# A change to a kernel

A Trainium2 kernel in raw Bass. Each change is traced through the code before it is run; then its result is given, and at the end why.

## The inputs

From the reference program:

~~~python
kernel_name = 'mk_vit_tower_cls_d4_tok_img768_r4_af86bf'
~~~

The reference program's inputs, by name, type and shape:

~~~text
x: float32 [64, 64, 64, 3]
cls_tok: float32 [1, 1, 192]
L0_tok_W: float32 [768, 192]
L0_tok_b: float32 [192]
L0_tok_pos_emb: float32 [16, 192]
L0_attn_qkv_w: float32 [576, 192]
L0_attn_qkv_b: float32 [576]
L0_attn_proj_w: float32 [192, 192]
L0_attn_proj_b: float32 [192]
L0_attn_q_norm_w: float32 [16]
L0_attn_k_norm_w: float32 [16]
L0_ffn_norm1_w: float32 [192]
L0_ffn_w_qkv: float32 [192, 1152]
L0_ffn_w_out: float32 [768, 192]
L0_ffn_norm2_w: float32 [192]
L0_ffn_w_router: float32 [192, 16]
L0_ffn_w_gate_up: float32 [16, 192, 768]
L0_ffn_w_down: float32 [16, 384, 192]
L1_attn_A_real: float32 [192, 64]
L1_attn_A_imag: float32 [192, 64]
L1_attn_B_mat: float32 [192, 64]
L1_attn_C_mat: float32 [192, 64]
L1_attn_log_delta: float32 [192]
L1_ffn_w1: float32 [768, 192]
L1_ffn_b1: float32 [768]
L1_ffn_alpha_w1: float32 [768]
L1_ffn_alpha_a1: float32 [192]
L1_ffn_w2: float32 [192, 768]
L1_ffn_b2: float32 [192]
L1_ffn_alpha_w2: float32 [192]
L1_ffn_alpha_a2: float32 [768]
L2_attn_qkv_w: float32 [576, 192]
L2_attn_qkv_b: float32 [576]
L2_attn_qkv_B: float32 [576, 192]
L2_attn_proj_w: float32 [192, 192]
L2_attn_proj_b: float32 [192]
L2_attn_proj_B: float32 [192, 192]
L2_ffn_moe0_W1: float32 [192, 768]
L2_ffn_moe0_b1: float32 [768]
L2_ffn_moe0_W2: float32 [768, 192]
L2_ffn_moe0_b2: float32 [192]
L2_ffn_A1_W: float32 [5, 192, 768]
L2_ffn_A1_b: float32 [5, 768]
L2_ffn_A2_W: float32 [5, 768, 192]
L2_ffn_A2_b: float32 [5, 192]
L2_ffn_G_W: float32 [6, 192, 2]
L2_ffn_mids: int32 [64]
L3_attn_sp_w: float32 [16, 192]
L3_attn_sp_b: float32 [16]
L3_attn_in_w: float32 [576, 192]
L3_attn_in_b: float32 [576]
L3_attn_out_w: float32 [192, 192]
L3_attn_out_b: float32 [192]
L3_attn_qw: float32 []
L3_ffn_Wg: float32 [192, 4]
L3_ffn_bg: float32 [4]
L3_ffn_W1: float32 [4, 192, 768]
L3_ffn_b1: float32 [4, 768]
L3_ffn_W2: float32 [4, 768, 192]
L3_ffn_b2: float32 [4, 192]
~~~

## The kernel

This version passes the check below. Parts that the changes do not touch are left out, as marked.

~~~python
from contextlib import ExitStack
import numpy as np
import concourse.bass as bass
from concourse import mybir
from concourse.alu_op_type import AluOpType as ALU
F32 = mybir.dt.float32
BF16 = mybir.dt.bfloat16
I32 = mybir.dt.int32
U32 = mybir.dt.uint32
ACT = mybir.ActivationFunctionType
AX_X = mybir.AxisListType.X
B = 64
NP = 16
N = NP + 1
T = B * N
D = 192
HD = 96
HN = 12
HW = 16
HH = HN // 2
NC = 4
IC = B // NC
CW = IC * N
GI = 8
GPC = IC // GI
NG = B // GI
GW = GI * N
SLOT = 32
# ... lines 29 to 46 left out
class Env:
# ... lines 48 to 59 left out
    def idle_products(self, n, bank, width=512):
        for _ in range(n):
            self.nc.tensor.matmul(self.ps[bank][:, 0:width], self.ident, self.con[:, 0:width], start=True, stop=True)
# ... lines 63 to 75 left out
def cols(env, name):
    a, n = COLS[name]
    return env.vec[:, a:a + n]
def chunk(ap3, c):
    return ap3[:, :, c * CW:(c + 1) * CW]
class Norm:
    def __init__(self, env, name, x, done, counts, var_banks=(1,) * NC, left=0):
        self.env, self.x, self.done, self.counts, self.var_banks = env, x, done, counts, list(var_banks)
# ... lines 84 to 92 left out
    def mean(self, pe, c):
# ... lines 94 to 101 left out
        nc, env = self.env.nc, self.env
# ... lines 103 to 105 left out
    def centre(self, dve, c):
        nc, env = self.env.nc, self.env
        dve.wait_ge(self.mean_ready, c + 1)
        nc.vector.tensor_tensor(chunk(self.x, c), chunk(env.h, c), env.ps[self.mean_bank][0:HD, None, 0:CW].broadcast_to([HD, 2, CW]),
                                ALU.subtract).then_inc(self.centred, 1)
    def square(self, act, c):
        nc, env = self.env.nc, self.env
        act.wait_ge(self.centred, c + 1)
        if c >= 2:
            act.wait_ge(self.var_ready, c - 1)
        nc.scalar.activation(env.sq[:, c % 2], chunk(self.x, c), ACT.Square).then_inc(self.squared, 1)
    def var(self, pe, c):
        nc, env = self.env.nc, self.env
# ... lines 119 to 126 left out
    def rstd(self, act, c):
        nc, env = self.env.nc, self.env
        act.wait_ge(self.var_ready, c + 1)
        if c >= 2:
            act.wait_ge(self.ready, c - 1)
        nc.scalar.activation(env.rs[:, c % 2], env.ps[self.var_banks[c]][0:HD, 0:CW], ACT.Ln, bias=env.ln_eps[0:HD, :]).then_inc(self.log_var, 1)
        act.wait_ge(self.log_var, c + 1)
        nc.scalar.activation(env.rs[:, c % 2], env.rs[:, c % 2], ACT.Exp, scale=-0.5).then_inc(self.rstd_ready, 1)
    def scale(self, dve, c):
        nc, env = self.env.nc, self.env
        dve.wait_ge(self.rstd_ready, c + 1)
        nc.vector.tensor_tensor(chunk(self.x, c), chunk(self.x, c), env.rs[:, c % 2, None, :].broadcast_to([HD, 2, CW]),
                                ALU.mult).then_inc(self.ready, 1)
    def overlapped(self, first, second, engine, start, stop=NC, begun=False):
# ... lines 141 to 146 left out
class Weights:
    def __init__(self, env, region, name, dram):
        self.env, self.region, self.name, self.dram = env, region, name, dram
        self.allocate()
    def sb(self, n, shape, dt=F32):
        return self.region.enter_context(self.env.nc.sbuf_tensor(f"{self.name}_{n}", shape, dt))
# ... lines 153 to 245 left out
class Response:
    def __init__(self, env, region, dram):
        nc = env.nc
        def sb(n, shape):
            return region.enter_context(nc.sbuf_tensor("response_" + n, shape, F32))
        self.env, self.prm_dram, self.steps = env, dram["prm"], 0
# ... lines 252 to 357 left out
    def sum_up(self, dve):
        dve.wait_ge(self.ready, 1)
        self.env.nc.vector.reduce_sum(self.env.taps[:], self.y[:], AX_X)
def stage_tokens(env, patches, w, pos, response, ahead=()):
    nc = env.nc
    with ExitStack() as ctx:
# ... lines 364 to 371 left out
        ln = Norm(env, "tok_ln", env.x, placed, [2 * (c + 1) for c in range(NC)], var_banks=(1, 2, 3, 1), left=1)
# ... lines 373 to 418 left out
        def _(dve):
# ... lines 420 to 425 left out
            for c in range(NC):
                for m in range(2):
                    dve.wait_ge(embedded, 2 * c + m + 1)
                    src = env.ps[2 * c + m][0:HD, 0:IC * NP].rearrange("p (i n) -> p i n", n=NP)
# ... lines 430 to 452 left out
def stage_narrow_attention(env, name, weights, rms=False, quantum=False, response=None, ahead=(), before=None, left=0, first_rms=None, router=None):
    nc = env.nc
    x, ps = env.x, env.ps
    HP = HN + 1 if quantum else HN
    with ExitStack() as ctx:
# ... lines 458 to 470 left out
        pt = sb("pt", [N * HH, 2, 4, 128])
# ... lines 472 to 474 left out
        ct = sb("ct", [128, 2, 2, D])
# ... lines 476 to 478 left out
        xt_ready, xt_taken = sem("xt_ready"), sem("xt_taken")
        qk_evicted, k_spread = sem("qk_evicted"), [sem("k0_spread"), sem("k1_spread")]
        vt_zero, v_padded, v_taken, v_written, v_in = sem("vt_zero"), sem("v_padded"), sem("v_taken"), sem("v_written"), [sem("v0_in"), sem("v1_in")]
        qk_ready = qk_evicted
        if rms:
            rsq = sb("rsq", [HD, 2, CW])
            rrs = sb("rrs", [HD, 2, CW])
            head_sq, head_ms, head_log, head_rstd, head_scaled = (
                sem(n) for n in ("head_squared", "head_ms", "head_log", "head_rstd", "head_scaled"))
            qk_ready = head_scaled
        if quantum:
# ... lines 490 to 496 left out
            gated_b = sb("gated_b", [HD, 2, 2])
            gated_mask = sb("gated_mask", [128, 4])
            tiny = sb("tiny", [128, 2])
            (s_proj, s_taken, s_squared, s_norm, s_factor, s_scaled, ov_squared, fid_ready, spread, qt_ready, qt_moved, gate_step) = (
                sem(n) for n in (
                    "s_proj", "s_taken", "s_squared", "s_norm", "s_factor", "s_scaled", "overlap_squared", "fidelity_ready",
# ... lines 503 to 508 stand in the diff
        ln = Norm(env, name + "_ln", x, added, [2 * (c + 1) for c in range(NC)], var_banks=(0,) * NC, left=left)
        L = NC - 1
        if first_rms is not None:
            first_rms.bank, first_rms.ready_src = ps[3], ln.ready
        carried = range(before.kept, NC) if before is not None else ()
# ... lines 514 to 516 left out
        NT = 4
        @block.sync
        def _(sp):
            def write_values(c):
                rows = v_rows[c, 0:2 * CW].rearrange("(a t) d -> t a d", a=2)
                for u in range(2):
                    sp.wait_ge(v_taken, 2 * c + 1)
                    sp.dma_start(rows[128 * u:128 * (u + 1)], vtok[:, c % 2, u * D:(u + 1) * D].rearrange("p (a d) -> p a d", a=2)).then_inc(v_written, 16)
                for a in range(2):
                    sp.wait_ge(v_taken, 2 * c + 2)
                    sp.dma_start(rows[256:CW, a], vtok[SLOT * (a + 1) - (CW - 256):SLOT * (a + 1), c % 2, 2 * D:2 * D + HD]).then_inc(v_written, 16)
            def read_values(c):
# ... lines 529 to 531 left out
                else:
                    sp.wait_ge(ctx_ready, GPC * (c - 1))
                for h in range(HH):
                    sp.dma_start(vt_rows[h::HH, c % 2, :, h * HW:(h + 1) * HW],
                                 bass.AP(v_rows.tensor, c * (2 * CW + 1) * HD + h * HW, [[HD, N + 1], [N * HD, 2 * IC], [1, HW]])).then_inc(v_in[c % 2], 16)
# ... lines 537 to 548 left out
        def _(pe):
# ... lines 550 to 558 left out
            def project_k(c):
                for m in range(2):
# ... lines 561 to 568 stand in the diff
                if c in carried:
                    pe.wait_ge(before.ready, c + 1)
# ... lines 571 to 579 stand in the diff
                        nc.tensor.matmul(v_bank[:, u * D:(u + 1) * D], tokens, wqkv[:, a, 2 * D:3 * D], start=a == 0, stop=a == 1)
                for a in range(2):
                    tokens = chunk(x, c)[:, a, CW - SLOT:CW]
                    for m in range(2):
                        last = nc.tensor.matmul(v_bank[SLOT * m:SLOT * (m + 1), 2 * D:2 * D + HD], tokens,
                                                wqkv[:, a, 2 * D + m * HD:2 * D + (m + 1) * HD], start=a == 0, stop=a == 1)
                last.then_inc(v_proj, 1)
            def states():
                for m in range(2):
                    for a in range(2):
                        for c in range(NC):
                            last = nc.tensor.matmul(ps[4 + m][SLOT * c:SLOT * (c + 1), 0:CW], wsp[:, a, m * SLOT:(m + 1) * SLOT],
                                                    chunk(x, c)[:, a], start=a == 0, stop=a == 1)
                    last.then_inc(s_proj, 1)
            def state_norms():
                pe.wait_ge(s_taken, 2)
                pe.wait_ge(s_squared, 1)
# ... lines 597 to 609 stand in the diff
                for a in range(2):
                    pe.wait_ge(k_spread[a], c + 1)
                if g >= 2:
                    pe.wait_ge(shifted, g - 1)
# ... lines 614 to 616 left out
                for i in range(GI):
                    i16 = (g % GPC) * GI + i
                    for a in range(2):
                        o = (i // 4) * HN * N + a * HH * N
                        last = nc.tensor.matmul(bank[SLOT * (i % 4):SLOT * (i % 4 + 1), o:o + HH * N],
# ... lines 622 to 628 stand in the diff
                    o = 2 * HN * N + (i // 4) * 2 * N
                    last = nc.tensor.matmul(bank[SLOT * (i % 4):SLOT * (i % 4 + 1), o:o + 2 * N],
                                            st[SLOT * c:SLOT * (c + 1), 0, i16 * N:i16 * N + SLOT], st[SLOT * c:SLOT * (c + 1), :, i16 * N:(i16 + 1) * N],
                                            start=True, stop=True)
                last.then_inc(scored, 1)
# ... lines 634 to 640 stand in the diff
                        last = nc.tensor.transpose(ps[6][0:4 * N, (2 * f + a) * HD:(2 * f + a + 1) * HD],
                                                   x[:, a, o:o + 4 * N], env.ident[0:HD, 0:HD])
# ... lines 643 to 656 stand in the diff
                c = g // GPC
# ... lines 658 to 671 stand in the diff
            def turn_fidelities(c):
                pe.wait_ge(spread, 2 * GPC * (c + 1))
                if c:
                    pe.wait_ge(ln.log_var, c)
                for g in range(GPC):
                    for f in range(2):
                        o = (2 * g + f) * 128
                        last = nc.tensor.transpose(ps[0][0:4 * N, o:o + QR],
                                                   px[0:QR, g, f].rearrange("p i k -> p (i k)"), env.ident[0:QR, 0:QR])
# ... lines 681 to 694 stand in the diff
                pe.wait_ge(ctx_evicted, 2 * GPC * (c + 1))
                for m in range(2):
# ... lines 697 to 705 left out
                    if quantum:
                        pe.wait_ge(qt_moved, c + 1)
                        pe.wait_ge(xt_taken, GPC * (c + 1))
                    for f in range(2 * GPC if quantum else 0):
                        last = nc.tensor.matmul(to[0:HD, f * 4 * N:(f + 1) * 4 * N], xt[:, f // 2, f % 2, m],
                                                qt[:, f // 2, f % 2].rearrange("p (i n) -> p i n", n=SLOT)[:, :, 0:N],
                                                start=False, stop=f == 2 * GPC - 1)
                    last.then_inc(o_proj, 1)
# ... lines 714 to 792 stand in the diff
                if router is None:
                    env.idle_products(1, 2)
                else:
                    pe.wait_ge(router.small_in, 48)
                    pe.wait_ge(ln.ready, L)
# ... lines 798 to 804 left out
        def _(act):
            pre = name
            def take(c, t):
# ... lines 808 to 810 left out
                if c >= 2:
                    if is_k:
                        act.wait_ge(k_spread[m], c - 1)
                    else:
                        act.wait_ge(scored, GPC * (c - 1))
                dst = (k if is_k else q)[:, c % 2, m, 0:CW]
                bias = cols(env, pre + ("_kb" if is_k else "_qb"))[0:HD, m:m + 1]
                nc.scalar.activation(dst, ps[2 + m][0:HD, 0:CW], ACT.Identity, bias=bias).then_inc(qk_evicted, 1)
                if rms:
                    act.wait_ge(qk_evicted, n + 1)
                    if n >= 2:
                        act.wait_ge(head_ms, n - 1)
                    nc.scalar.activation(rsq[:, n % 2], dst, ACT.Square).then_inc(head_sq, 1)
            def take_states():
                for m in range(2):
                    act.wait_ge(s_proj, m + 1)
                    nc.scalar.activation(st[:, m, 0:CW], ps[4 + m][:, 0:CW], ACT.Identity,
                                         bias=cols(env, name + ("_spb", "_spbx")[m])).then_inc(s_taken, 1)
                act.wait_ge(s_taken, 1)
                nc.scalar.activation(ssq[:], st[:, 0, 0:CW], ACT.Square).then_inc(s_squared, 1)
            def take_norms(n):
# ... lines 832 to 838 left out
            def square_overlaps(g):
# ... lines 840 to 842 left out
                nc.scalar.activation(osq[:, g % 2].rearrange("p f e k -> p (f e k)"), ps[4 + g % 2][:, 2 * HN * N:2 * HN * N + 4 * N],
                                     ACT.Square, scale=HW ** 0.25).then_inc(ov_squared, 1)
            def head_rms(t):
# ... lines 846 to 852 stand in the diff
                act.wait_ge(v_proj, c + 1)
                if c >= 2:
                    act.wait_ge(v_written, 64 * (c - 1))
                nc.scalar.activation(vtok[:, c % 2, 0:2 * D], v_bank[:, 0:2 * D], ACT.Copy).then_inc(v_taken, 1)
                nc.scalar.activation(vtok[0:64, c % 2, 2 * D:2 * D + HD], v_bank[0:64, 2 * D:2 * D + HD], ACT.Copy).then_inc(v_taken, 1)
            def take_inputs(g):
                act.wait_ge(xt_ready, g + 1)
                if g >= 2:
                    act.wait_ge(o_proj, 2 * (g // GPC))
                nc.scalar.activation(xt[:, g % 2].rearrange("p f a d -> p (f a d)"), ps[6][0:4 * N, 0:4 * HD],
                                     ACT.Copy).then_inc(xt_taken, 1)
            def exponent(g):
                act.wait_ge(shifted, g + 1)
                nc.scalar.activation(p[:, g % 2], p[:, g % 2], ACT.Exp, scale=HW ** -0.5).then_inc(expd, 1)
            def take_weights(g):
# ... lines 868 to 874 stand in the diff
                    act.wait_ge(o_proj, 2 * c)
                nc.scalar.activation(qt[:, :, :, 0:QR], ps[0][0:4 * N, :].rearrange("p (g f q) -> p g f q", g=GPC, f=2)[:, :, :, 0:QR],
                                     ACT.Copy).then_inc(qt_moved, 1)
            def take_context(g):
                c = g // GPC
                act.wait_ge(ct_turned, g + 1)
                if c >= 2:
                    act.wait_ge(o_proj, 2 * (c - 1))
# ... lines 883 to 889 stand in the diff
            if quantum:
                act.wait_ge(gate_in, 16)
                nc.scalar.activation(gate[:, 0:1], gate[:, 0:1], ACT.Exp, scale=-1.0).then_inc(gate_step, 1)
# ... lines 893 to 977 stand in the diff
        @block.gpsimd
# ... lines 979 to 989 left out
        def _(dve):
            V = nc.vector
            def head_scale(c, t):
                n, m = NT * c + t, t % 2
                dst = (k if t < 2 else q)[:, c % 2, m, 0:CW]
                dve.wait_ge(head_rstd, n + 1)
                wcol = cols(env, name + ("_kn" if t < 2 else "_qn"))[0:HD, 0:1]
                V.scalar_tensor_tensor(dst, dst, wcol, rrs[:, n % 2], ALU.mult, ALU.mult).then_inc(head_scaled, 1)
            def spread_keys(c, a):
                dve.wait_ge(qk_ready, NT * c + a + 1)
                if c >= 2:
                    dve.wait_ge(scored, GPC * (c - 1))
                V.tensor_tensor(kx[:, c % 2, a].rearrange("p i (k h) -> p i k h", h=HH),
                                k[:, c % 2, a].rearrange("p (i k) -> p i k", k=N)[:, :, :, None].broadcast_to([HD, IC, N, HH]),
                                env.head_mask[:, None, None, :].broadcast_to([HD, IC, N, HH]), ALU.mult).then_inc(k_spread[a], 1)
            def add(c):
                for m in range(2):
                    dve.wait_ge(o_proj, 2 * c + m + 1)
                    hc = chunk(env.h, c)[:, m]
                    V.scalar_tensor_tensor(hc, ps[1 - m][0:HD, 0:CW], ob[:, m:m + 1], hc,
                                           ALU.add, ALU.add).then_inc(added, 1)
            def shift(g):
# ... lines 1012 to 1028 left out
                V.tensor_tensor(pg, ps[4 + g % 2][:, 0:PC].rearrange("p (j k h) -> p j k h", j=4, h=HH),
                                mx[:, g % 2, 0:4 * HH].rearrange("p (j h) -> p j h", h=HH)[:, :, None, :].broadcast_to([128, 4, N, HH]),
                                ALU.subtract).then_inc(shifted, 1)
            def total(g):
                dve.wait_ge(expd, g + 1)
                V.reduce_sum(sm[:, g % 2, 0:4 * HH].rearrange("p (j h) -> p j h", h=HH),
                             p[:, g % 2, 0:PC].rearrange("p (j k h) -> p j h k", j=4, h=HH), AX_X).then_inc(summed, 1)
                if quantum:
                    V.reduce_sum(sm[:, g % 2, 4 * HH:], p[:, g % 2, PC:].rearrange("p (f k) -> p f k", k=N), AX_X).then_inc(summed, 1)
# ... lines 1038 to 1040 left out
                if quantum:
                    if g >= 2:
                        dve.wait_ge(qt_ready, g // GPC)
                    for f in range(2):
                        V.scalar_tensor_tensor(px[:, g % 2, f], p[:, g % 2, None, PC + f * N:PC + (f + 1) * N].broadcast_to([128, 4, N]),
                                               sm[:, g % 2, 4 * HH + f:4 * HH + f + 1], gated_mask[:, :, None].broadcast_to([128, 4, N]),
                                               ALU.mult, ALU.mult).then_inc(spread, 1)
            def scale_context(g):
                dve.wait_ge(ctx_ready, g + 1)
# ... lines 1050 to 1056 stand in the diff
                dve.wait_ge(s_factor, 4)
                V.tensor_tensor(st[:, 0, 0:CW], st[:, 0, 0:CW], srs[:], ALU.mult).then_inc(s_scaled, 1)
                dve.wait_ge(s_taken, 2)
                V.scalar_tensor_tensor(st[:, 1, 0:CW], st[:, 1, 0:CW], env.conj[:, 0:1], srs[:], ALU.mult, ALU.mult)\
                    .then_inc(s_scaled, 1)
            if quantum:
# ... lines 1063 to 1068 left out
                V.tensor_scalar(gate[:, 1:2], gate[:, 0:1], -1.0, 1.0, ALU.mult, ALU.add).then_inc(gate_step, 1)
                dve.wait_ge(gate_step, 4)
# ... lines 1071 to 1125 stand in the diff
                ln.scale(dve, L)
        return ln
class Rms:
    def __init__(self, env, name, src, dst, w, bank, ready_src=None, per_chunk=1, early=False):
        self.bank = env.ps[bank]
        new_sem = env.handed_sem if early else env.sem
        self.env, self.src, self.dst, self.w, self.ready_src, self.per_chunk = env, src, dst, w, ready_src, per_chunk
# ... lines 1133 to 1137 left out
    def square(self, act, c):
        nc, env = self.env.nc, self.env
        if self.ready_src is not None:
            act.wait_ge(self.ready_src, self.per_chunk * (c + 1))
        if c >= 2:
            act.wait_ge(self.mean_ready, c - 1)
        nc.scalar.activation(self.sq[:, c % 2], chunk(self.src, c), ACT.Square).then_inc(self.squared, 1)
    def mean(self, pe, c):
        nc, env = self.env.nc, self.env
# ... lines 1147 to 1152 left out
    def factor(self, act, c):
        nc, env = self.env.nc, self.env
# ... lines 1155 to 1160 left out
    def scale(self, dve, c):
        nc = self.env.nc
        dve.wait_ge(self.factor_ready, c + 1)
        for a in range(2):
            nc.vector.scalar_tensor_tensor(chunk(self.dst, c)[:, a], chunk(self.src, c)[:, a], self.w[0:HD, a:a + 1],
                                           self.rs[:, c % 2], ALU.mult, ALU.mult).then_inc(self.ready, 1)
def stage_wide_attention(env, name, weights, n1, before, router, ahead=()):
    nc = env.nc
    x, x2, ps = env.x, env.x2, env.ps
    JQ = QH // 2
    R = JQ * N
    KC = KVH * N
    KS = KVH * SLOT
    TQK = JQ + KVH
    NT = TQK + 2
    RB = 4
    with ExitStack() as ctx:
# ... lines 1178 to 1192 left out
        pt = sb("pt", [KS, 2, 2, GI, R])
# ... lines 1194 to 1196 left out
        L = NC - 1
        n1.bank, n1.ready_src = ps[0], before.ready
        before.mean_bank = before.var_banks[L] = 1
# ... lines 1200 to 1203 left out
        scored, masked, maxed, shifted, expd, summed, inverted, normed = (
# ... lines 1205 to 1217 left out
        def _(pe):
# ... lines 1219 to 1237 left out
            def scores(g):
# ... lines 1239 to 1261 left out
            def weigh(g, u):
# ... lines 1263 to 1278 left out
            def project_out(c, parts):
# ... lines 1280 to 1337 left out
        def _(act):
            def take(c, t):
# ... lines 1340 to 1353 left out
            def take_values(g):
                n = fill_of(g, 0)
                act.wait_ge(filled, n + 1)
                if g >= 2:
                    act.wait_ge(filled, fill_of(g - 2, 6) + 1)
                nc.scalar.activation(vt[:, g % 2].rearrange("p i d -> p (i d)"), ps[6 + n % 2][0:KS, 0:GI * WD], ACT.Copy).then_inc(moved, 1)
            def exponent(g):
                act.wait_ge(shifted, g + 1)
                nc.scalar.activation(s[:], s[:], ACT.Exp, scale=WD ** -0.5).then_inc(expd, 1)
# ... lines 1363 to 1435 left out
        def _(dve):
# ... lines 1437 to 1456 left out
            def shift(g):
# ... lines 1458 to 1519 left out
def stage_routed_ffn(env, name, router, experts, src, E, K, TL, norm_out, load_experts=False, out=None):
    nc = env.nc
    ps = env.ps
# ... lines 1523 to 1532 left out
    with ExitStack() as ctx:
# ... lines 1534 to 1541 left out
        before = sb("before", [RT, NR + 1, E])
# ... lines 1543 to 1556 left out
        if top2:
# ... lines 1558 to 1562 left out
            spare = xtok[:, 1].rearrange("p t d -> p (t d)")
# ... lines 1564 to 1585 left out
        ln = Norm(env, name + "_ln", env.x, added, [-(-(c + 1) * CW // RT) for c in range(NC)], var_banks=(1, 6, 7, 1), left=2 if norm_out else 0)
# ... lines 1587 to 1988 left out
            def add(t):
                dve.wait_ge(out_turned, t + 1)
                hc = env.h[:, :, t * RT:t * RT + rows(t)]
                V.tensor_tensor(hc, hc, ps[2 + t % 4][0:HD, 0:2 * RT].rearrange("p (a r) -> p a r", a=2)[:, :, 0:rows(t)], ALU.add)\
                    .then_inc(added, 1)
# ... lines 1994 to 2013 left out
def stage_convolution(env, name, quant, before, ahead=()):
    nc = env.nc
    x, ps = env.x, env.ps
# ... lines 2017 to 2020 left out
    with ExitStack() as ctx:
# ... lines 2022 to 2034 left out
        ln = Norm(env, name + "_ln", x, final, [2 * (c + 1) for c in range(NC)], var_banks=(1, 4, 5, 6))
# ... lines 2036 to 2043 left out
        def _(pe):
# ... lines 2045 to 2055 left out
            def turn_weights(n):
# ... lines 2057 to 2096 left out
        def _(act):
# ... lines 2098 to 2100 left out
            def take_weights(n):
                which, a, f0, count = turns[n]
                act.wait_ge(quant_step, n + 1)
                if which == 0:
                    nc.scalar.activation(q1[:, a, f0 * 128:(f0 + count) * 128], ps[2 + n % 2][0:HD, 0:count * 128], ACT.Copy).then_inc(turned, 1)
                else:
                    nc.scalar.activation(q2[:, f0:f0 + count].rearrange("p f d -> p (f d)"), ps[2 + n % 2][:, 0:count * D], ACT.Copy).then_inc(turned, 1)
# ... lines 2108 to 2149 left out
            def add(c):
                dve.wait_ge(conv_ready, c + 1)
                hc = chunk(env.h, c)[:, 0]
                V.tensor_tensor(hc, hc, ps[4 + c][0:HD, 0:CW], ALU.add).then_inc(final, 1)
                hl = env.h4[:, 1, c * IC:(c + 1) * IC, J1:]
                V.tensor_tensor(hl, hl, ps[4 + c][0:HD, CW:CW + LATE].rearrange("p (b n) -> p b n", b=IC), ALU.add).then_inc(final, 1)
# ... lines 2156 to 2205 left out
    x, ps = env.x, env.ps
# ... lines 2207 to 2221 left out
        ln = Norm(env, name + "_ln", x, added, [2 * (c + 1) for c in range(NC)], var_banks=(3, 6, 7, 3), left=1)
# ... lines 2223 to 2319 left out
            def add(c):
                dve.wait_ge(biased, 2 * (c + 1))
                for m in range(2):
                    dve.wait_ge(down_ready, 2 * c + m + 1)
                    hm = chunk(env.h, c)[:, m]
                    V.scalar_tensor_tensor(hm, ps[4 + m][0:HD, 0:CW], s2[:, m:m + 1], hm, ALU.mult, ALU.add).then_inc(added, 1)
# ... lines 2326 to 2344 left out
def stage_class_ffn(env, name, weights, before, ahead=()):
    nc = env.nc
    x, ps = env.x, env.ps
# ... lines 2348 to 2353 left out
    XW = NCLS * B
    with ExitStack() as ctx:
# ... lines 2356 to 2371 left out
        ln = Norm(env, name + "_ln", x, pair_added, [4] * NC, var_banks=(1, 4, 5, 6))
        L = NC - 1
        before.var_banks[L] = 1
# ... lines 2375 to 2455 left out
        def _(act):
# ... lines 2457 to 2469 left out
            for e, (member, pos) in enumerate(ups):
                w = B * len(range(NCLS)[pos])
                for f in range(NF):
                    act.wait_ge(up_ready, n + 1)
                    nc.scalar.activation(hx[:, member, f, pos], ps[2 + n % 2][:, 0:w].rearrange("p (n b) -> p n b", b=B), ACT.Gelu,
                                         bias=cols(env, f"{name}_eb1{e}")[:, f:f + 1]).then_inc(gelu_ready, 1)
# ... lines 2476 to 2548 left out
    head_mean = np.zeros((128, HD), np.float32)
    head_mean[:HD] = (f[:, None] // HW == f[None] // HW) / HW
    ident = np.eye(128, dtype=np.float32)
# ... lines 2552 to 2562 left out
    earlier = np.triu(np.ones((128, 128), np.float32), 1)
# ... lines 2564 to 2576 left out
    return [("earlier", earlier), ("valid", valid), ("lane_no", lane_no), ("tile_no", tile_no), ("row_no", row_no), ("slot_no", slot_no), ("expert_no", expert_no), ("same_tile", same_tile), ("same_expert", same_expert), ("ones", ones), ("image_mask", image_mask), ("conj", conj), ("slot_sum", slot_sum), ("cos", cos), ("sin", sin), ("causal", causal),
            ("mean_w", mean_w), ("head_mask", head_mask), ("head_mean", head_mean), ("ident", ident)]
# ... lines 2579 to 2581 left out
        env = Env(nc, ctx)
        env.h = env.sb("h", [HD, 2, T])
        env.h4 = env.h[:, :, :].rearrange("p a (b n) -> p a b n", n=N)
        env.x = env.sb("x", [HD, 2, T])
        env.x2 = env.sb("x2", [HD, 2, T])
        env.taps = env.sb("taps", [HD, 2, N])
        env.sq = env.sb("ln_sq", [HD, 2, 2, CW])
        env.rs = env.sb("ln_rs", [HD, 2, CW])
        env.ln_eps = env.sb("ln_eps", [128, 1])
        env.rms_eps = env.sb("rms_eps", [128, 1])
        env.vec = env.sb("vec", [128, d["vec"].shape[1]])
        env.vec_dram = d["vec"]
        env.vec_in = env.keep_sem("vec_in")
        env.con = env.sb("con", [128, con_n])
        env.con_dram = d["con"]
        env.con_in = env.keep_sem("con_in")
# ... lines 2598 to 2600 left out
        env.mean_w, env.head_mask, env.head_mean, env.ident = con("mean_w", HD), con("head_mask", HD), con("head_mean", HD), con("ident", 128)
        env.ones, env.image_mask, env.conj = con("ones", 128), con("image_mask", 128), con("conj", 128)
        env.slot_sum = con("slot_sum", 128)
        env.earlier, env.valid, env.tile_no = con("earlier", 128), con("valid", 128), con("tile_no", 128)
        env.row_no, env.slot_no, env.expert_no = con("row_no", 128), con("slot_no", 128), con("expert_no", 128)
        env.lane_no = con("lane_no", 128)
        env.same_tile, env.same_expert = con("same_tile", 128), con("same_expert", 128)
        env.x_rows = {"moe": nc.dram_tensor("moe_x_rows", (1 + T, D), F32).ap(),
                      "f3": nc.dram_tensor("f3_x_rows", (1 + T, 2 * D), F32).ap()}
        env.y_rows = nc.dram_tensor("y_rows", (MOE_TILES * 128 + 2 * T, D), F32).ap()
        env.row_zero = env.keep_sem("row_zero")
        env.cos, env.sin, env.causal = con("cos", 128), con("sin", 128), con("causal", QH // 2 * N)
        env.psall = ctx.enter_context(nc.psum_tensor("banks", [128, 8, 512], F32))
        env.ps = [env.psall[:, i, :] for i in range(8)]
# ... lines 2615 to 2677 left out
    for n, src in (("aa1", "alpha_a1"), ("aa2", "alpha_a2")):
# ... lines 2679 to 2691 left out
    more = [("s1_ld", halves(g["L1_attn_log_delta"])), ("f1_b1", tiles(g["L1_ffn_b1"])), ("f1_aw1", tiles(g["L1_ffn_alpha_w1"])),
            ("f1_b2", halves(g["L1_ffn_b2"])), ("f1_aw2", halves(g["L1_ffn_alpha_w2"])),
            ("f2_pb1", tiles(g["L2_ffn_moe0_b1"])), ("f2_pb2", halves(g["L2_ffn_moe0_b2"])),
            ("a3_spb", slots(g["L3_attn_sp_b"])), ("a3_spbx", slots(g["L3_attn_sp_b"][swap]))]
    for e in range(5):
        more += [(f"f2_eb1{e}", tiles(g["L2_ffn_A1_b"][e])), (f"f2_eb2{e}", halves(g["L2_ffn_A2_b"][e]))]
    for n, bias, out in (("a2", g["L2_attn_qkv_b"], g["L2_attn_proj_b"]), ("a3", g["L3_attn_in_b"], g["L3_attn_out_b"])):
# ... lines 2699 to 2724 left out
~~~

## The check

Each version is built for the chip and then run in the instruction-level simulator with its race detector on. The run must end, and the outputs must be finite and agree with the reference within bounds. A version can fail by a data race, a semaphore race, a deadlock, NaN or inf, wrong values, a read of memory that it has not written, or a refusal by the build. The simulator fills memory that was never written with NaN and refuses most reads of bytes that still belong to an earlier tile.

## Change 1, to the kernel above

~~~diff
--- before.py
+++ after.py
@@ -503,6 +503,13 @@
                     "q_spread", "qt_ready", "qt_moved", "gate_step"))
         scored = sem("scored")
         v_bank = ps[6]
+        G = GPC * NC
+        turn_bank = [ps[7]] * (G - 1) + [ps[4]]
+        ctx_bank = [ps[1]] * (G - 1) + [ps[2]]
+        ctx_turn_bank = [ps[7]] * (G - 1) + [ps[5]]
+        spare = 3 if quantum else 6
+        def head_bank(t):
+            return ps[6] if t >= 4 else ps[0] if t % 2 else ps[7]
         maxed, shifted, expd, summed, inverted = (sem(n) for n in ("maxed", "shifted", "expd", "summed", "inverted"))
         pt_ready, pt_evicted, ctx_ready, ct_scaled, ct_turned, ctx_evicted, added = (
             sem(n) for n in ("pt_ready", "pt_evicted", "ctx_ready", "ct_scaled", "ct_turned", "ctx_evicted", "added"))
@@ -561,8 +568,8 @@
                     if c >= 1:
                         pe.wait_ge(qk_evicted, NT * (c - 1) + 2 + m + 1)
                     project(c, 1, k_proj, m)
-            def project_q(c):
-                for m in range(2):
+            def project_q(c, halves=(0, 1)):
+                for m in halves:
                     pe.wait_ge(qk_evicted, NT * c + m + 1)
                     project(c, 0, q_proj, m)
             def values(c):
@@ -571,9 +578,9 @@
                 if c >= 1:
                     pe.wait_ge(v_taken, 2 * c)
                 if c >= 2 and quantum:
-                    pe.wait_ge(xt_taken, 2 * (c - 2) + 1)
+                    pe.wait_ge(xt_taken, 2 * (c - 1))
                 elif c >= 2 and rms:
-                    pe.wait_ge(head_log, NT * (c - 1) + 2)
+                    pe.wait_ge(head_log, NT * c)
                 for u in range(2):
                     for a in range(2):
                         tokens = chunk(x, c)[:, a, 128 * u:128 * (u + 1)]
@@ -597,13 +604,13 @@
                 nc.tensor.matmul(ps[5][:, 0:CW], env.slot_sum, ssq[:], start=True, stop=True).then_inc(s_norm, 1)
             def head_mean_square(t):
                 pe.wait_ge(head_sq, t + 1)
-                if t == 0:
-                    pe.wait_ge(v_taken, 4)
-                elif t % NT == 2 and NT < t < NT * (NC - 1):
-                    pe.wait_ge(v_taken, 2 * (t // NT + 2))
-                if t > 0:
+                if t >= NT and t % NT == 0:
+                    pe.wait_ge(v_taken, 2 * min(t // NT + 1, NC))
+                if t >= NT:
                     pe.wait_ge(head_log, t)
-                nc.tensor.matmul(ps[6][0:HD, 0:CW], env.head_mean, rsq[:, t % 2], start=True, stop=True).then_inc(head_ms, 1)
+                elif t >= 2:
+                    pe.wait_ge(head_log, t - 1)
+                nc.tensor.matmul(head_bank(t)[0:HD, 0:CW], env.head_mean, rsq[:, t % 2], start=True, stop=True).then_inc(head_ms, 1)
             def scores(g):
                 c = g // GPC
                 pe.wait_ge(qk_ready, NT * c + NT)
@@ -622,7 +629,7 @@
                                                 q[:, c % 2, a, i16 * N:i16 * N + SLOT], kx[:, c % 2, a, i16, :],
                                                 start=True, stop=True)
                 if quantum and g == 0:
-                    env.idle_products(2, 7)
+                    env.idle_products(1, 7)
                     pe.wait_ge(s_scaled, 2)
                 for i in range(GI if quantum else 0):
                     i16 = (g % GPC) * GI + i
@@ -634,7 +641,8 @@
             def turn_inputs(g):
                 if g >= 1:
                     pe.wait_ge(xt_taken, g)
-                pe.wait_ge(v_taken, 2 * min(g // 2 + 2 + g % 2, NC))
+                if g % 2 == 0:
+                    pe.wait_ge(v_taken, 2 * min(g // 2 + 2, NC))
                 for f in range(2):
                     for a in range(2):
                         o = (g * GI + 4 * f) * N
@@ -643,14 +651,16 @@
                 last.then_inc(xt_ready, 1)
             def turn_weights(g):
                 pe.wait_ge(expd, g + 1)
-                if g % 2:
+                if g == G - 1:
+                    pe.wait_ge(shifted, g)
+                elif g % 2:
                     pe.wait_ge(pt_evicted, g)
                 elif g:
                     pe.wait_ge(ctx_evicted, 2 * g)
                 for f in range(2):
                     for a in range(2):
                         j = 2 * f + a
-                        last = nc.tensor.transpose(ps[7][0:HH * N, j * 128:(j + 1) * 128],
+                        last = nc.tensor.transpose(turn_bank[g][0:HH * N, j * 128:(j + 1) * 128],
                                                    p[:, g % 2, j * HH * N:(j + 1) * HH * N], env.ident)
                 last.then_inc(pt_ready, 1)
             def weigh(g):
@@ -658,14 +668,16 @@
                 pe.wait_ge(pt_evicted, g + 1)
                 if g % GPC == 0:
                     pe.wait_ge(v_in[c % 2], 16 * HH * (c // 2 + 1))
-                if g >= 1:
+                if g == G - 1:
+                    pe.wait_ge(qk_evicted, NT * NC)
+                elif g >= 1:
                     pe.wait_ge(ct_scaled, g)
                 if g >= 1 and g % GPC == 0:
                     pe.wait_ge(added, 2 * (g // GPC - 1) + 1)
                 for i in range(GI):
                     for a in range(2):
                         o = (i // 4) * D + a * HD
-                        last = nc.tensor.matmul(ps[1][SLOT * (i % 4):SLOT * (i % 4 + 1), o:o + HD],
+                        last = nc.tensor.matmul(ctx_bank[g][SLOT * (i % 4):SLOT * (i % 4 + 1), o:o + HD],
                                                 pt[:, g % 2, 2 * (i // 4) + a, SLOT * (i % 4):SLOT * (i % 4 + 1)],
                                                 vt[:, c % 2, a, (g % GPC) * GI + i, :], start=True, stop=True)
                 last.then_inc(ctx_ready, 1)
@@ -681,14 +693,16 @@
                 last.then_inc(qt_ready, 1)
             def turn_context(g):
                 pe.wait_ge(ct_scaled, g + 1)
-                if g % GPC == 0:
-                    pe.wait_ge(pt_evicted, g + 2)
+                if g == G - 1:
+                    pe.wait_ge(shifted, G)
+                elif g % GPC == 0:
+                    pe.wait_ge(pt_evicted, g + (1 if g == G - GPC else 2))
                 else:
                     pe.wait_ge(ctx_evicted, 2 * g)
                 for f in range(2):
                     for a in range(2):
                         j = 2 * a + f
-                        last = nc.tensor.transpose(ps[7][0:HD, j * 128:(j + 1) * 128], ct[:, g % 2, f, a * HD:(a + 1) * HD], env.ident)
+                        last = nc.tensor.transpose(ctx_turn_bank[g][0:HD, j * 128:(j + 1) * 128], ct[:, g % 2, f, a * HD:(a + 1) * HD], env.ident)
                 last.then_inc(ct_turned, 1)
             def project_out(c):
                 pe.wait_ge(wo_in, 32 if quantum else 16)
@@ -714,79 +728,95 @@
             pe.wait_ge(w_in, 16)
             if quantum:
                 pe.wait_ge(wo_in, 32)
+            if quantum:
+                states()
             values(0)
             if quantum:
-                states()
+                state_norms()
             project_k(0)
-            values(1)
-            for c in carried:
-                before.mean(pe, c)
-            if quantum:
-                env.idle_products(1, 7)
-                state_norms()
-            project_q(0)
-            for c in carried:
-                before.var(pe, c)
+            project_q(0, (0,))
             if rms:
                 head_mean_square(0)
+            project_q(0, (1,))
+            if rms:
                 head_mean_square(1)
+            values(1)
             if rms:
                 head_mean_square(2)
+                env.idle_products(1, 4)
                 head_mean_square(3)
-            env.idle_products(5 if rms else 2 if before is None else 1, 7)
+                env.idle_products(2, 4)
+                for c in carried:
+                    before.mean(pe, c)
             scores(0)
-            if rms:
-                env.idle_products(1, 7)
+            if not rms:
+                for c in carried:
+                    before.mean(pe, c)
             scores(1)
-            for c in range(NC):
-                more = c + 1 < NC
-                if more:
-                    project_k(c + 1)
-                elif first_rms is not None:
-                    first_rms.mean(pe, 0)
-                else:
-                    env.idle_products(2, 2)
+            for c in range(NC - 1):
+                project_k(c + 1)
+                if c == 0:
+                    for b in carried:
+                        before.var(pe, b)
                 if quantum:
                     turn_inputs(2 * c)
                 turn_weights(2 * c)
-                if rms and more:
+                if rms:
                     head_mean_square(NT * (c + 1))
-                if more:
-                    project_q(c + 1)
-                elif first_rms is not None:
-                    first_rms.mean(pe, 1)
-                else:
-                    env.idle_products(2, 2)
+                project_q(c + 1)
                 weigh(2 * c)
-                if rms and more:
+                if rms:
                     head_mean_square(NT * (c + 1) + 1)
                 turn_weights(2 * c + 1)
                 if c >= 1:
                     ln.mean(pe, c - 1)
-                if c + 2 < NC:
+                else:
+                    env.idle_products(1, 7, 256)
+                if rms:
+                    head_mean_square(NT * (c + 1) + 2)
+                elif quantum:
+                    turn_inputs(2 * c + 1)
+                elif c + 2 < NC:
                     values(c + 2)
-                elif not more:
-                    env.idle_products(1, 2)
-                if rms and more:
-                    head_mean_square(NT * (c + 1) + 2)
-                if quantum:
-                    turn_inputs(2 * c + 1)
+                else:
+                    env.idle_products(2, 6)
                 turn_context(2 * c)
                 weigh(2 * c + 1)
-                if rms and more:
+                if rms:
                     head_mean_square(NT * (c + 1) + 3)
+                if rms or quantum:
+                    if c + 2 < NC:
+                        values(c + 2)
+                    else:
+                        env.idle_products(2, 6 if rms else 3)
                 if c >= 1:
                     ln.var(pe, c - 1)
-                if more:
-                    scores(2 * c + 2)
+                scores(2 * c + 2)
                 turn_context(2 * c + 1)
                 if quantum:
                     turn_fidelities(c)
-                if more:
-                    scores(2 * c + 3)
-                else:
-                    env.idle_products(2, 2)
+                scores(2 * c + 3)
                 project_out(c)
+            if quantum:
+                turn_inputs(2 * L)
+            turn_weights(2 * L)
+            turn_weights(2 * L + 1)
+            ln.mean(pe, L - 1)
+            weigh(2 * L)
+            if quantum:
+                turn_inputs(2 * L + 1)
+            weigh(2 * L + 1)
+            if first_rms is not None:
+                first_rms.mean(pe, 0)
+            ln.var(pe, L - 1)
+            turn_context(2 * L)
+            turn_context(2 * L + 1)
+            if quantum:
+                turn_fidelities(L)
+            if first_rms is not None:
+                first_rms.mean(pe, 1)
+            env.idle_products(1, spare)
+            project_out(L)
             if not left:
                 env.idle_products(1, 2)
                 ln.mean(pe, L)
@@ -846,7 +876,7 @@
                 act.wait_ge(head_ms, t + 1)
                 if t >= 2:
                     act.wait_ge(head_scaled, t - 1)
-                nc.scalar.activation(rrs[:, t % 2], ps[6][0:HD, 0:CW], ACT.Ln, bias=env.rms_eps[0:HD, :]).then_inc(head_log, 1)
+                nc.scalar.activation(rrs[:, t % 2], head_bank(t)[0:HD, 0:CW], ACT.Ln, bias=env.rms_eps[0:HD, :]).then_inc(head_log, 1)
                 act.wait_ge(head_log, t + 1)
                 nc.scalar.activation(rrs[:, t % 2], rrs[:, t % 2], ACT.Exp, scale=-0.5).then_inc(head_rstd, 1)
             def take_values(c):
@@ -868,7 +898,7 @@
                 act.wait_ge(pt_ready, g + 1)
                 if g >= 2:
                     act.wait_ge(ctx_ready, g - 1)
-                nc.scalar.activation(pt[:, g % 2].rearrange("p a b -> p (a b)"), ps[7][0:HH * N, 0:512], ACT.Copy).then_inc(pt_evicted, 1)
+                nc.scalar.activation(pt[:, g % 2].rearrange("p a b -> p (a b)"), turn_bank[g][0:HH * N, 0:512], ACT.Copy).then_inc(pt_evicted, 1)
             def take_fidelities(c):
                 act.wait_ge(qt_ready, c + 1)
                 if c >= 1:
@@ -883,7 +913,7 @@
                 for a in range(2):
                     o = (g % GPC) * GW
                     bias, scale = (gated_b[:, 0, a:a + 1], gate[0:HD, 1:2]) if quantum else (cols(env, pre + "_vb")[0:HD, a:a + 1], 1.0)
-                    src = ps[7][0:HD, 256 * a:256 * (a + 1)].rearrange("p (i s) -> p i s", s=SLOT)[:, :, 0:N]
+                    src = ctx_turn_bank[g][0:HD, 256 * a:256 * (a + 1)].rearrange("p (i s) -> p i s", s=SLOT)[:, :, 0:N]
                     nc.scalar.activation(cx[:, c % 2, a, o:o + GW].rearrange("p (i n) -> p i n", n=N), src, ACT.Identity,
                                          bias=bias, scale=scale).then_inc(ctx_evicted, 1)
             act.preload_act_table_set("natural_log_exp_and_others")
@@ -893,85 +923,95 @@
             act.wait_ge(pad_zero, 3 if quantum else 1)
             if quantum:
                 act.wait_ge(gate_step, 5)
+            if quantum:
+                take_states()
             take_values(0)
             if quantum:
-                take_states()
-            for t in range(2):
-                take(0, t)
-                if t == 0:
-                    take_values(1)
-                if quantum:
-                    take_norms(t)
+                take_norms(0)
+            take(0, 0)
+            if quantum:
+                take_norms(1)
+            take(0, 1)
+            if quantum:
+                take_norms(2)
             if rms:
-                before.square(act, L)
-                take(0, 2)
                 head_rms(0)
-                take(0, 3)
+            take(0, 2)
+            if quantum:
+                take_norms(3)
+            if rms:
                 head_rms(1)
-                before.rstd(act, L)
+            take(0, 3)
+            if rms:
                 head_rms(2)
                 head_rms(3)
-            else:
-                for c in carried:
-                    before.square(act, c)
-                for t in range(2, 4):
-                    take(0, t)
-                    if quantum:
-                        take_norms(t)
-                for c in carried:
-                    before.rstd(act, c)
+            take_values(1)
             if quantum:
                 square_overlaps(0)
             exponent(0)
+            for c in carried:
+                before.square(act, c)
             if quantum:
                 square_overlaps(1)
-            for c in range(NC):
-                more = c + 1 < NC
-                if more:
-                    take(c + 1, 0)
-                    take(c + 1, 1)
-                elif first_rms is not None:
-                    first_rms.square(act, 0)
-                    first_rms.square(act, 1)
+            for c in range(NC - 1):
+                take(c + 1, 0)
+                take(c + 1, 1)
+                if c == 0:
+                    for b in carried:
+                        before.rstd(act, b)
                 if quantum:
                     take_inputs(2 * c)
                 take_weights(2 * c)
-                if rms and more:
+                if rms:
                     head_rms(NT * (c + 1))
-                if not more and first_rms is not None:
-                    first_rms.factor(act, 0)
                 exponent(2 * c + 1)
-                if more:
-                    take(c + 1, 2)
-                if rms and more:
+                take(c + 1, 2)
+                if rms:
                     head_rms(NT * (c + 1) + 1)
-                if more:
-                    take(c + 1, 3)
+                take(c + 1, 3)
                 take_weights(2 * c + 1)
-                if not more and first_rms is not None:
-                    first_rms.factor(act, 1)
-                if c + 2 < NC:
+                if not rms and not quantum and c + 2 < NC:
                     take_values(c + 2)
                 if c >= 1:
                     ln.square(act, c - 1)
-                if rms and more:
+                if rms:
                     head_rms(NT * (c + 1) + 2)
                 if quantum:
                     take_inputs(2 * c + 1)
                 take_context(2 * c)
-                if rms and more:
+                if rms:
                     head_rms(NT * (c + 1) + 3)
+                if (rms or quantum) and c + 2 < NC:
+                    take_values(c + 2)
                 if c >= 1:
                     ln.rstd(act, c - 1)
-                if quantum and more:
+                if quantum:
                     square_overlaps(2 * c + 2)
                 take_context(2 * c + 1)
                 if quantum:
                     take_fidelities(c)
-                if more:
-                    exponent(2 * c + 2)
-                if quantum and more:
+                exponent(2 * c + 2)
+                if quantum:
                     square_overlaps(2 * c + 3)
+            exponent(2 * L + 1)
+            if quantum:
+                take_inputs(2 * L)
+            take_weights(2 * L)
+            take_weights(2 * L + 1)
+            ln.square(act, L - 1)
+            if quantum:
+                take_inputs(2 * L + 1)
+            if first_rms is not None:
+                first_rms.square(act, 0)
+                first_rms.square(act, 1)
+                first_rms.factor(act, 0)
+            take_context(2 * L)
+            take_context(2 * L + 1)
+            if quantum:
+                take_fidelities(L)
+            ln.rstd(act, L - 1)
+            if first_rms is not None:
+                first_rms.factor(act, 1)
             if not left:
                 ln.square(act, L)
                 ln.rstd(act, L)
@@ -1050,7 +1090,7 @@
                 if g >= 2:
                     dve.wait_ge(ct_turned, g - 1)
                 V.tensor_tensor(ct[:, g % 2].rearrange("p f (h d) -> p f h d", d=HW),
-                                ps[1][:, 0:2 * D].rearrange("p (f h d) -> p f h d", f=2, d=HW),
+                                ctx_bank[g][:, 0:2 * D].rearrange("p (f h d) -> p f h d", f=2, d=HW),
                                 sm[:, g % 2, 0:4 * HH].rearrange("p (f h) -> p f h", f=2)[:, :, :, None].broadcast_to([128, 2, HN, HW]),
                                 ALU.mult).then_inc(ct_scaled, 1)
             def scale_states():
@@ -1071,55 +1111,62 @@
                 V.tensor_scalar(gated_b[:, 1], cols(env, name + "_ob")[0:HD, :], gate[0:HD, 1:2], None, ALU.mult)
                 V.tensor_scalar(gated_b[:, 0], cols(env, name + "_vb")[0:HD, :], gate[0:HD, 1:2], None, ALU.mult).then_inc(gate_step, 1)
                 dve.wait_ge(gate_step, 5)
+            ob = gated_b[:, 1] if quantum else cols(env, name + "_ob")[0:HD, :]
+            if rms:
+                head_scale(0, 0)
+            spread_keys(0, 0)
+            if rms:
+                head_scale(0, 1)
+            spread_keys(0, 1)
+            if rms:
+                head_scale(0, 2)
+                head_scale(0, 3)
+            if quantum:
+                scale_states()
+            shift(0)
             for c in carried:
                 before.centre(dve, c)
-            if rms:
-                for t in range(2):
-                    head_scale(0, t)
-            spread_keys(0, 0)
-            spread_keys(0, 1)
-            if rms:
-                for t in range(2, 4):
-                    head_scale(0, t)
-            if quantum:
-                scale_states()
-            for c in carried:
-                before.scale(dve, c)
-            ob = gated_b[:, 1] if quantum else cols(env, name + "_ob")[0:HD, :]
-            shift(0)
-            for c in range(NC):
-                more = c + 1 < NC
+            for c in range(NC - 1):
                 shift(2 * c + 1)
                 if c >= 1:
                     add(c - 1)
-                if response is not None and c == NC - 1:
-                    response.sum_up(dve)
                 total(2 * c)
-                if more and not rms:
+                if not rms:
                     spread_keys(c + 1, 0)
                 total(2 * c + 1)
-                if rms and more:
+                if rms:
                     head_scale(c + 1, 0)
                 scale_context(2 * c)
-                if rms and more:
+                if c == 0:
+                    for b in carried:
+                        before.scale(dve, b)
+                if rms:
                     spread_keys(c + 1, 0)
                     head_scale(c + 1, 1)
-                if more:
-                    spread_keys(c + 1, 1)
-                if not more and first_rms is not None:
-                    first_rms.scale(dve, 0)
-                    first_rms.scale(dve, 1)
+                spread_keys(c + 1, 1)
                 if c >= 1:
                     ln.centre(dve, c - 1)
-                if rms and more:
+                if rms:
                     head_scale(c + 1, 2)
                 scale_context(2 * c + 1)
-                if rms and more:
+                if rms:
                     head_scale(c + 1, 3)
-                if more:
-                    shift(2 * c + 2)
+                shift(2 * c + 2)
                 if c >= 1:
                     ln.scale(dve, c - 1)
+            shift(2 * L + 1)
+            add(L - 1)
+            total(2 * L)
+            total(2 * L + 1)
+            ln.centre(dve, L - 1)
+            scale_context(2 * L)
+            scale_context(2 * L + 1)
+            if response is not None:
+                response.sum_up(dve)
+            ln.scale(dve, L - 1)
+            if first_rms is not None:
+                first_rms.scale(dve, 0)
+                first_rms.scale(dve, 1)
             add(L)
             if not left:
                 ln.centre(dve, L)
~~~

### Trace

1. The diff, in its order:
   - Setup: adds `G` = 8, `turn_bank` (ps[7] for g 0..6, ps[4] for 7), `ctx_bank` (ps[1], last ps[2]), `ctx_turn_bank` (ps[7], last ps[5]), `spare`, and `head_bank` (ps[7] or ps[0] for t below 4, then ps[6]).
   - `project_q` takes `halves`. `values` waits on different counts of `xt_taken` and `head_log`.
   - `head_mean_square` has new waits and a bank per t. `scores` issues one idle product on bank 7 instead of two. `turn_inputs` waits on `v_taken` only for even g.
   - `turn_weights`, `weigh` and `turn_context` use the bank lists, with special waits at g = 7.
   - The PE prologue, loop (now c = 0..2) and tail are reordered. A new `env.idle_products(1, 7, 256)` appears.
   - ACT: `head_rms`, `take_weights` and `take_context` read the new banks, and the program is reordered.
   - DVE: `scale_context` reads `ctx_bank[g]`, and the program is reordered.

2. Do the names exist before use? `GPC` = 16/8 = 2 and `NC` = 4, so `G` = 8 and the indices 0..7 fit all three lists. `L` is set before the blocks. `ob` is assigned before any `add` call. This closes.

3. Does the rms prologue deadlock?
   - PE order: k halves, q half 0, hms(0), q half 1, hms(1), values(1), hms(2), hms(3).
   - ACT order: take(0,0), take(0,1), head_rms(0), take(0,2), head_rms(1), take(0,3), head_rms(2), head_rms(3), take_values(1).
   - take(0,2) has n = 2 and waits `head_ms` >= 1, which hms(0) gives. take(0,3) waits `head_ms` >= 2, which hms(1) gives.
   - hms(2) waits `head_log` >= 1 and hms(3) waits 2. Both come from earlier ACT work.
   - head_rms(2) needs `head_scaled` >= 1, and DVE issues `head_scale(0, 0)` first. No cycle appears.

4. Are the prologue head banks reused safely?
   - hms(2) writes ps[7] after `head_log` >= 1, which is the completed Ln read for t = 0. hms(3) writes ps[0] after `head_log` >= 2, the read for t = 1.
   - At t = 4 the bank is ps[6]. The waits are `v_taken` >= 2*min(2,4) = 4 and `head_log` >= 4, so both value chunks have been evicted. This closes.

5. Does `before.mean` on PE meet the ps[0] read of `head_rms(3)`? In rms it follows hms(3) with only two idle products on bank 4 between. The norm's mean bank and the hidden waits of `mean` are in left-out lines. This stays undecided and does not carry the verdict.

6. The special banks of g = 7:
   - `turn_weights(7)` writes ps[4] after `shifted` >= 7. That count covers shift(6), the last reader of the scores in ps[4 + 6 % 2] = ps[4]. In quantum, `square_overlaps(6)` also reads ps[4]. On ACT it precedes exponent(6) and exponent(7), and `expd` >= 8 therefore covers it, since the Trainium skill's PSUM page gives ScalarE a strict FIFO queue.
   - `weigh(7)` writes ps[2] after `qk_evicted` >= 16, so the last projection has been read.
   - `turn_context(7)` writes ps[5] after `shifted` >= 8, when shift(7) has read it. `square_overlaps(7)` precedes exponent(7) on ACT, and the `pt_evicted` chain carries that order. These close.

7. Main loop, PE, c = 0, bank 7:
   - `turn_weights(0)` waits `expd` >= 1 and writes `turn_bank[0]` = ps[7], columns 0:512.
   - `weigh(0)` waits `pt_evicted` >= 1, so ACT has read that fill.
   - `turn_weights(1)` has g % 2 = 1 and waits `pt_evicted` >= 1. It writes `turn_bank[1]` = ps[7], columns j*128 for j = 0..3, and its last transpose raises `pt_ready` to 2.
   - The next statement is `if c >= 1: ln.mean(...)`, `else: env.idle_products(1, 7, 256)`. At c = 0 the else branch runs.

8. What does that idle product touch? The body is `self.nc.tensor.matmul(self.ps[bank][:, 0:width], self.ident, self.con[:, 0:width], start=True, stop=True)`. With bank 7 and width 256 it writes ps[7], all 128 partitions, columns 0:256. It carries no wait and no increment.

9. Is the fill of `turn_weights(1)` already evicted by then?
   - Its reader is `take_weights(1)`: `act.wait_ge(pt_ready, g + 1)`, which is `pt_ready` >= 2, then a copy from `turn_bank[g][0:HH * N, 0:512]`, which is ps[7][0:102, 0:512].
   - That read starts only after the last transpose. The idle matmul directly follows the same transpose on PE.
   - No PE wait on `pt_evicted` >= 2 lies between them. The first is in `turn_context(0)`, `pe.wait_ge(pt_evicted, g + 2)`, or in `weigh(1)`, and both come later.
   - The reader therefore cannot precede the matmul by any semaphore, and nothing makes it follow the matmul either: `pt_ready` counts only the transposes.

10. Is there any stage where the branch is avoided? The else branch depends only on c, not on `rms`, `quantum` or `before`. Each narrow-attention stage runs it once, the first one included. No line between rewrites the bank or restores the transposed weights.

11. What would the effect be? The PE write and the ACT read meet on bank 7, partitions 0..101, columns 0:256, unordered. The Trainium skill's PSUM page states that a TensorE write and a ScalarE access on one bank and quadrant at the same time is a `PSUM_COLLISION` error. Because MATMULs run in program order, the constants would usually land over columns 0:256 of the transposed weights. Half of pt for g = 1 would then hold wrong numbers, finite ones, but the unordered pair exists whatever the timing.

12. Other new idle products:
    - `env.idle_products(1, 4)` and `(2, 4)` in the rms prologue precede `scores(0)`, when ps[4] holds nothing awaited.
    - `env.idle_products(2, 6)` at c = 2 in rms follows hms(15), whose result `head_rms` reads from ps[6]. `head_mean_square(NT * (c + 1) + 3)` at t = 15 writes ps[6] and raises `head_ms`, and the idle matmuls follow it directly with no wait between. The same unordered write against an ACT read appears there.
    - In the plain stage the same call at c = 2 lands after values(3) was issued at c = 1. Its eviction comes before later `pt_evicted` counts, so that one closes.

13. Ranking: the idle product on bank 7 at c = 0 runs in every narrow-attention stage, on every schedule, and comes before the bank 6 case. No deadlock was found ahead of it. The forecast is a data race, reported between the idle matmul's write to ps[7] and `take_weights(1)`'s read. Wrong values would be only its consequence.

Verdict before the run: it fails with a data race (chance of passing: 4 in 100).

### Result

The version failed with a data race.

~~~text
PsumBankConflict: PSUM bank conflict (core 0): Activation READ(banks) and the earlier PE WRITE(banks) both use PSUM bank 7, partitions 0-31, and nothing orders them: the earlier instruction is PE instruction #164 and engine Activation is only synchronized with PE instructions through #163.
Prior Instruction I-600 :  PE Matmult out=[dt.float32@banks_set+3584:[[4096, 128], [1, 256]]] in=[dt.float32@con_set:[[1215, 128], [1, 256]], dt.float32@con_set+1087:[[1215, 128], [1, 128]]] start_tensor_calc=True stop_tensor_calc=True tile_size=(128, 128) tile_position=(0, 0) 
Current Instruction I-1171 : ACT Activation wait:S[a0_pt_ready]>=2 out=[dt.float32@a0_pt_set+512:[[1024, 102], [1, 512]]] in=[dt.float32@banks_set+3584:[[4096, 102], [1, 512]], 0, 1, 0] func=ActivationFunctionType.Copy  update:S[a0_pt_evicted]++1
~~~

## Trying a fix

Step 9: I-600 is `env.idle_products(1, 7, 256)`, writing behind the transposes counted in `pt_ready` >= 2, while I-1171 is `take_weights(1)`. Issued before `turn_weights(1)`, it follows `pt_evicted` >= 1. Step 12's bank 6 call has the same slip and takes bank 3.

~~~diff
--- before.py
+++ after.py
@@ -768,9 +768,9 @@
                 if rms:
                     head_mean_square(NT * (c + 1) + 1)
+                if c == 0:
+                    env.idle_products(1, 7, 256)
                 turn_weights(2 * c + 1)
                 if c >= 1:
                     ln.mean(pe, c - 1)
-                else:
-                    env.idle_products(1, 7, 256)
                 if rms:
                     head_mean_square(NT * (c + 1) + 2)
@@ -789,5 +789,5 @@
                         values(c + 2)
                     else:
-                        env.idle_products(2, 6 if rms else 3)
+                        env.idle_products(2, 3)
                 if c >= 1:
                     ln.var(pe, c - 1)
~~~

`weigh(0)` has waited for `take_weights(0)`, so bank 7 is free, and `turn_weights(1)` then overwrites the filler before raising `pt_ready`. At c = 2, `weigh(5)` waits `pt_evicted` >= 6; `take(3, 3)` precedes `take_weights(5)` on ACT, so bank 3 is read out. No semaphore count changes. The remaining risk is a hidden second fault, chiefly the left-out norm banks around `before.mean`, since the run stopped in the first attention stage. Chance of passing: 80 in 100.

The patched version deadlocked.

~~~text
DeadlockException: Deadlock detected!
simulate(): machine quiescent with 22 timeline(s) still parked — deadlock:
  core 0 I-8024: parked on DeviceAcquire { device: Engine { engine: PE, component: WAIT_STAGE }, role: OTHER, parts: DeviceParts { mask: 65535, mode: 0 } }
  core 0 I-8024: parked on SemWait { wait: SyncWait { sync_type: semaphore, id: 158, ant_name: Some("a3_ln_log_var"), wait_mode: sem_ge_imm, wait_value: Some(3), wait_reg: None }, receive_overhead_ns: 29 }
  core 0 I-8025: parked on DeviceAcquire { device: Engine { engine: PE, component: WAIT_STAGE }, role: OTHER, parts: DeviceParts { mask: 65535, mode: 0 } }
  core 0 I-8026: parked on DeviceAcquire { device: Engine { engine: PE, component: WAIT_STAGE }, role: OTHER, parts: DeviceParts { mask: 65535, mode: 0 } }
[cut]
~~~

### A second try, on top of the first

The first race no longer shows; the run now reaches stage `a3` and a deadlock that the race hid. I-8024 on PE is parked on `a3_ln_log_var` with wait value 3. That fits `turn_fidelities(L)`: L = 3, so its `pe.wait_ge(ln.log_var, c)` asks for 3. `ln.rstd(act, L - 1)` with c = 2 gives the third increment. The changed ACT tail places it behind `take_fidelities(L)`, which waits `qt_ready` >= c + 1 = 4. Only `turn_fidelities(3)` raises `qt_ready` to 4, so PE and ACT wait for each other. In the loop `ln.rstd(act, c - 1)` precedes `take_fidelities(c)`. The repair has to restore that order in the tail. Dropping the PE wait would instead let the transposes meet the Ln read of `ps[0]`. The cut remainder of the message names nothing relied on here.

~~~diff
--- before.py
+++ after.py
@@ -1008,7 +1008,7 @@
             take_context(2 * L)
             take_context(2 * L + 1)
+            ln.rstd(act, L - 1)
             if quantum:
                 take_fidelities(L)
-            ln.rstd(act, L - 1)
             if first_rms is not None:
                 first_rms.factor(act, 1)
~~~

`ln.rstd(act, L - 1)` needs `var_ready` >= 3 from `ln.var(pe, L - 1)`, which PE issues before `turn_context(2 * L)`, and `ready` >= 1 from the loop. Neither depends on the fidelities, so `log_var` reaches 3 and the cycle opens. Stages without `quantum` keep their order. The risk is another fault later in `a3`, such as the bank 3 idle product in the tail, or in a later stage. Chance of passing: 85 in 100.

The patched version passed the check.

The runs confirm that both reported faults are gone under the check; the patched version was not run on a chip. The patch cures them by order: the filler precedes the fill it would overwrite, and `ln.rstd` precedes `take_fidelities(L)`. It gives up the filler's place behind `turn_weights(1)` and moves the `rms` filler at `c = 2` to bank 3. No run tested that second move alone, so it rests on the printed waits. The second try's claim that the third `log_var` increment does not depend on the last fidelities also rests on the waits inside `mean` and `var`, which are partly left out; the passing run bears it out.

## Why change 1 failed

Two engines on one PSUM bank and quadrant must be ordered, and a semaphore orders only what its increment covers. The message and the Trainium skill's PSUM page both give the rule. Before the change no filler stood between `turn_weights(1)` and `turn_context(0)`; `values(2)` wrote ps[6] there.

The deadlock has a second rule. A wait can never be met when its increment stands, in another engine's program order, behind a wait that needs this engine to go on. Before the change the ACT loop ran `ln.rstd(act, c - 1)` ahead of `take_fidelities(c)` for the last chunk too. Unrolling that chunk into a tail reversed the two, while `turn_fidelities` on PE kept its wait.

On a chip. The page gives `PSUM_COLLISION` if the accesses overlap. If the idle matmul finishes before the read, it has replaced half of the transposed weights with columns of `con`.

The trace in hindsight. The forecast was right for the first fault, and steps 7 to 9 decided it. Step 9 quotes the `turn_context` wait as `pe.wait_ge(pt_evicted, g + 2)`, which is the line the diff removes. The new line adds `(1 if g == G - GPC else 2)`, and at g = 0 it still waits for 2, so the conclusion stands.

Step 3 followed the waits of the rms prologue alone. No step followed the tail of a `quantum` stage, and the deadlock that the race hid was there. Step 13 found no deadlock ahead of the race, and the first run indeed stopped at the race.

Step 5 rested on the left-out lines of `mean`, and it stays undecided here; the patched version's run reports no conflict. The second fault in step 12, idle products on ps[6] beside the `head_rms(15)` read, follows from the printed lines but no run reported it. The patched version puts them on bank 3 after `weigh(5)`, whose wait for `pt_evicted` >= 6 covers the last projection's read.

To carry over. When filler matmuls are added or moved between a PSUM fill and its evacuation, check that no other engine still has to read the filler's bank, or that a wait which PE has already passed covers that read, directly or through a later count or another semaphore. When a loop's last pass is unrolled into a tail, compare the order of each engine's calls with the loop's and follow every wait across engines again.
